# A change to a kernel

A Trainium2 kernel in raw Bass. Each change is traced through the code before it is run; then its result is given, and at the end why.

## The inputs

From the reference program:

~~~python
kernel_name = 'mk_gnn_resnorm_d4_gnn_r16_31a1ea'
~~~

The reference program's inputs, by name, type and shape:

~~~text
x: float32 [3125, 64]
src: int32 [103125]
dst: int32 [103125]
edge_attr_16: float32 [103125, 16]
edge_type_16: int32 [103125]
edge_type_4: int32 [103125]
edge_weight1: float32 [103125, 1]
L0_gnn_We: float32 [16, 64]
L0_gnn_be: float32 [64]
L0_gnn_W1: float32 [64, 64]
L0_gnn_b1: float32 [64]
L0_gnn_W2: float32 [64, 64]
L0_gnn_b2: float32 [64]
L1_gnn_We1: float32 [64, 128]
L1_gnn_as_e1: float32 [8, 16]
L1_gnn_ad_e1: float32 [8, 16]
L1_gnn_b_e1: float32 [128]
L1_gnn_bn1_g: float32 [128]
L1_gnn_bn1_b: float32 [128]
L1_gnn_We2: float32 [128, 256]
L1_gnn_as_e2: float32 [8, 32]
L1_gnn_ad_e2: float32 [8, 32]
L1_gnn_b_e2: float32 [32]
L1_gnn_Wd1: float32 [32, 128]
L1_gnn_as_d1: float32 [8, 16]
L1_gnn_ad_d1: float32 [8, 16]
L1_gnn_b_d1: float32 [128]
L1_gnn_bn2_g: float32 [128]
L1_gnn_bn2_b: float32 [128]
L1_gnn_Wd2: float32 [128, 512]
L1_gnn_as_d2: float32 [8, 64]
L1_gnn_ad_d2: float32 [8, 64]
L1_gnn_b_d2: float32 [64]
L2_gnn_W: float32 [4, 64, 64]
L2_gnn_b: float32 [4, 64]
L2_gnn_w_ih: float32 [192, 64]
L2_gnn_w_hh: float32 [192, 64]
L2_gnn_b_ih: float32 [192]
L2_gnn_b_hh: float32 [192]
L3_gnn_weight: float32 [16, 64, 64]
~~~

## The kernel

This version passes the check below. Parts that the changes do not touch are left out, as marked.

~~~python
from contextlib import ExitStack
import concourse.bass as bass
from concourse import mybir
ALU = mybir.AluOpType
ACT = mybir.ActivationFunctionType
AX = mybir.AxisListType.X
F32 = mybir.dt.float32
I32 = mybir.dt.int32
BF16 = mybir.dt.bfloat16
N, E, D = 3125, 103125, 64
NB = 25
NP = NB * 128
ACW = NP + 128
NS = 31
HALF = 50
NT = 806
NTP = 812
SP, SL = 116, 896
K = 13
# ... lines 20 to 25 left out
KG = 16
GR = [(c, min(KG, NT - c)) for c in range(0, NT, KG)]
NGR = len(GR)
SPL = 4064
class Sig:
    def __init__(self, sem, step=1):
        self.sem, self.step, self.sent, self.taken = sem, step, 0, 0
    def one(self):
        self.sent += self.step
        return self.sem, self.step
    def now(self):
        return self.sem, self.sent
# ... lines 38 to 40 left out
def build(nc, I, out):
    with ExitStack() as ctx:
# ... lines 43 to 52 left out
        ps = [ctx.enter_context(nc.psum_tensor(f"ps{i}", [128, 512], F32)) for i in range(8)]
        V, A, T = sig("dve_done"), sig("act_done"), sig("pe_done")
        t2v, t2a, a2v = sig("pe_for_dve"), sig("pe_for_act"), sig("act_for_dve")
# ... lines 56 to 58 left out
        ones = sb("ones", [1, 128])
# ... lines 60 to 65 left out
        xn = sb("xn", [128, NB, D])
        pool = sb("pool", [128, NP + 1600 + 18716])
        xT = pool[:, 0:NP]
        wl = pool[:, NP:NP + 1600]
        arena = pool[:, NP + 1600:NP + 1600 + 18716]
        ACC = sb("ACC", [128, 5 * SPL])
        acc4 = ACC[:, 0:4 * ACW].rearrange("p (i n) -> p i n", i=4)
        acc = acc4[:, 0, :]
# ... lines 74 to 83 left out
        onec = sb("onec", [128, 1])
# ... lines 85 to 87 left out
        node = sb("node", [128, NB], I32)
# ... lines 89 to 91 left out
        fpair = aux[:, 50:100].rearrange("p (b k) -> p b k", k=2)
# ... lines 93 to 101 left out
        cnt_d = dram("cnt_d", (NS << 21, 1), BF16)
        cnt4 = cnt_d.rearrange("(b p j c) o -> b p (j c o)", b=NS, p=128, c=128)
        key_d = dram("key_d", (SP, SL))
        flag_d = dram("flag_d", (4096, 2))
        cidx = arena[:, 17500:17500 + NT].bitcast(I32)
        cmul = arena[:, 10816:10816 + NT]
        cval = arena[:, 18306:18306 + 403].bitcast(BF16)
# ... lines 109 to 117 left out
        filled, flag0, flagged, counted = dsig("cnt_filled"), dsig("flag_zeroed"), dsig("flagged"), dsig("counted")
        counted_ready = sig("counts_ready")
# ... lines 120 to 123 left out
        mark = {}
# ... lines 125 to 143 left out
        def vector_carry(ends, back):
# ... lines 145 to 153 left out
            if back:
                v.tensor_tensor_scan(out=rv(cr[:, 0:SP - 1]), data0=rv(frow[0:1, 1, 1:SP]), data1=rv(er[:, 1:SP]),
                                     initial=0.0, op0=ALU.mult, op1=ALU.add).then_inc(*V.one())
            else:
                v.tensor_tensor_scan(out=cr[:, 1:SP], data0=frow[0:1, 0, 0:SP - 1], data1=er[:, 0:SP - 1],
                                     initial=0.0, op0=ALU.mult, op1=ALU.add).then_inc(*V.one())
# ... lines 160 to 304 left out
        def tensor_prep():
            t.wait_ge(*const.now())
            t.wait_ge(*mark["brow"])
            for i, (lo, hi) in enumerate(HALVES):
                mm = t.matmul(ps[i][:, 0:hi - lo], ones[0:1, 0:128], brow[:, lo:hi], start=True, stop=True)
            mm.then_inc(*t2v.one())
            t.wait_ge(*mark["cb"])
            for k in range(2):
                mm = t.transpose(ps[2][0:8, SP * k:SP * (k + 1)], cb[:, 8 * k:8 * k + 8], ident[0:SP, 0:SP])
# ... lines 314 to 321 left out
            for c0, m in ((0, 4), (4, 3)):
                for c in range(c0, c0 + m):
                    mm = t.transpose(ps[c0 // 4][:, SP * (c - c0):SP * (c - c0) + SP],
# ... lines 325 to 335 left out
        def sync_prep():
            s.dma_start(srcT[:, :], I["srcT"][:, :]).then_inc(*lists.one())
            s.dma_start(dstT[:, :], I["dstT"][:, :]).then_inc(*lists.one())
            s.dma_start(cst[:, :], I["cst"][:, :]).then_inc(*lists.one())
            s.dma_start(dst0[:, :], I["dst0"][:, :]).then_inc(*lists.one())
            s.dma_start(dstS, I["dstS"][:, :]).then_inc(*lists.one())
            s.dma_start(xn[:, :, :], I["x"].rearrange("(b p) f -> p b f", p=128)).then_inc(*lists.one())
            s.dma_start(xT[0:D, :], I["xT"][:, :]).then_inc(*lists.one())
            s.dma_start(srcS, I["srcS"][:, :]).then_inc(*srcs_in.one())
            s.dma_start(endT[:, :].bitcast(I32), I["dstN"][:, :]).then_inc(*next_in.one())
# ... lines 346 to 354 left out
        def vector_windows(gi):
            s0 = gi * K // 4 * 4
# ... lines 357 to 361 left out
        def vector_add_windows(gi, FA, o, added):
            regs = vector_windows(gi)
            for c, (k0, m) in enumerate(CHUNKS):
                bk = (NC_ * gi + c) % 6
                v.wait_ge(o["mm"].sem, NC_ * gi + c + 1)
                for i in range(m):
# ... lines 368 to 371 left out
                    add = v.tensor_tensor(out=win, in0=win, in1=ps[bk][0:FA, 128 * i:128 * i + 128], op=ALU.add)
                    add.then_inc(*(added.one() if i == m - 1 else V.one()))
        def gpsimd_gather(table, idx, gb, arrived, o):
            for gi in range(NG):
                b = gi % 2
                if gi >= 2:
                    g.wait_ge(o["mm"].sem, NC_ * (gi - 1))
                for k in range(K):
                    c = gi * K + k
                    g.indirect_dma_start(
                        out=gb[b][:, k, :], out_offset=None, in_=table,
                        in_offset=bass.IndirectOffsetOnAxis(ap=idx[:, c:c + 1], axis=0)).then_inc(*arrived[b].one())
        def vector_onehot(gi, oh, o):
            b = gi % 2
            if gi >= 2:
                v.wait_ge(o["mm"].sem, NC_ * (gi - 1))
# ... lines 388 to 390 left out
        def tensor_products(gi, msg, oh, FA, o, added):
            b = gi % 2
            for c, (k0, m) in enumerate(CHUNKS):
# ... lines 394 to 396 left out
                for i in range(m):
                    mm = t.matmul(ps[u % 6][0:FA, 128 * i:128 * i + 128], msg[:, k0 + i, :], oh[b][:, k0 + i, :],
                                  start=True, stop=True)
                mm.then_inc(*o["mm"].one())
# ... lines 401 to 409 left out
        def vector_layernorm():
# ... lines 411 to 415 left out
            v.tensor_reduce(out=mu, in_=xn[:, :, :], axis=AX, op=ALU.add).then_inc(*V.one())
# ... lines 417 to 419 left out
            v.tensor_tensor(out=xn[:, :, :], in0=xn[:, :, :], in1=br(mu), op=ALU.subtract).then_inc(*V.one())
            v.wait_ge(*V.now())
            v.tensor_tensor(out=sq, in0=xn[:, :, :], in1=xn[:, :, :], op=ALU.mult).then_inc(*V.one())
            v.wait_ge(*V.now())
            v.tensor_reduce(out=var, in_=sq, axis=AX, op=ALU.add).then_inc(*V.one())
# ... lines 425 to 430 left out
            v.tensor_tensor(out=xn[:, :, :], in0=xn[:, :, :], in1=br(rs), op=ALU.mult).then_inc(*V.one())
# ... lines 432 to 435 left out
        def vector_to_T():
            for j, b0 in enumerate(range(0, NB, 4)):
                nb = min(4, NB - b0)
                v.wait_ge(*t2v.next())
                v.tensor_copy(xT[0:D, 128 * b0:128 * (b0 + nb)], ps[j % 4][0:D, 0:128 * nb]).then_inc(*V.one())
                mark["toT", j] = V.now()
        def tensor_to_T():
            t.wait_ge(*mark["normed"])
            for j, b0 in enumerate(range(0, NB, 4)):
                nb = min(4, NB - b0)
                if j >= 4:
                    t.wait_ge(*mark["toT", j - 4])
                for b in range(b0, b0 + nb):
                    mm = t.transpose(ps[j % 4][0:D, 128 * (b - b0):128 * (b - b0) + 128], xn[:, b, :], ident[:, :])
                mm.then_inc(*t2v.one())
        def vector_add_transposed():
            for j, b0 in enumerate(range(0, NB, 8)):
                nb = min(8, NB - b0)
                v.wait_ge(*t2v.next())
                v.tensor_tensor(out=xn[:, b0:b0 + nb, :], in0=xn[:, b0:b0 + nb, :],
                                in1=ps[j % 4][:, 0:D * nb].rearrange("p (b f) -> p b f", f=D),
                                op=ALU.add).then_inc(*V.one())
        def tensor_add_transposed(src):
            for j, b0 in enumerate(range(0, NB, 8)):
                nb = min(8, NB - b0)
                for b in range(b0, b0 + nb):
                    mm = t.transpose(ps[j % 4][:, D * (b - b0):D * (b - b0) + D], src[0:D, 128 * b:128 * b + 128],
                                     ident[0:D, 0:D])
                mm.then_inc(*t2v.one())
        def norm_and_transpose():
            vector_layernorm()
            vector_to_T()
# ... lines 468 to 474 stand in the diff
        eam = sig("l0_edge_mm")
        o_m = 2 * K * 64 + 2 * K * 128
# ... lines 477 to 483 stand in the diff
            v.wait_ge(*V.now())
            v.wait_ge(*key_out.now())
            for j in range(2):
# ... lines 487 to 492 stand in the diff
                v.wait_ge(eam.sem, gi + 1)
                v.wait_ge(arrived_l0[b].sem, 16 * K * (gi // 2 + 1))
                if gi >= 2:
# ... lines 496 to 503 left out
                if gi < NGR:
                    vector_segments(gi)
                if gi:
                    vector_add_windows(gi - 1, 65, o_l0, added_l0)
            vector_add_windows(NG - 1, 65, o_l0, added_l0)
        def scalar_l0():
            a.wait_ge(*mark["l0_ready"])
            for gi in range(NG):
                b = gi % 2
                if gi >= 2:
                    a.wait_ge(o_l0["mm"].sem, NC_ * (gi - 1))
                a.wait_ge(*mark["l0_pre", gi])
                a.activation(mb[b][:, :, 0:64], gb0[b], ACT.Relu).then_inc(*o_l0["msg"].one())
        def tensor_l0():
            t.wait_ge(*w0.now())
            for gi in range(NG):
# ... lines 520 to 523 left out
                for k in range(K):
                    mm = t.matmul(ps[6 + k // 8][:, 64 * (k % 8):64 * (k % 8) + 64], ea[b][:, 128 * k:128 * k + 128],
                                  We, start=True, stop=True)
                mm.then_inc(*eam.one())
                t.wait_ge(o_l0["oh"].sem, gi + 1)
                t.wait_ge(o_l0["msg"].sem, gi + 1)
                tensor_products(gi, mb[b], oh0, 65, o_l0, added_l0)
        def sync_l0():
            s.dma_start(We[0:16, :], I["L0_gnn_We"][:, :]).then_inc(*w0.one())
            s.dma_start(We[16:17, :], I["L0_gnn_be"].unsqueeze(0)).then_inc(*w0.one())
# ... lines 534 to 540 stand in the diff
                b = gi % 2
                if gi >= 2:
                    s.wait_ge(eam.sem, gi - 1)
                s.dma_start(ea[b], I["eaT"][:, gi * K * 128:(gi + 1) * K * 128]).then_inc(*ea_in[b].one())
                sync_multiplicity(gi)
                sync_segments(gi)
        def gpsimd_l0():
            g.wait_ge(*lists.now())
            g.wait_ge(*mark["l0_ready"])
            gpsimd_gather(I["x"], srcT, gb0, arrived_l0, o_l0)
        vector_l0()
        scalar_l0()
        sync_l0()
        tensor_l0()
        gpsimd_l0()
        L = "L1_gnn_"
        gat_w = dsig("gat_w")
        def sync_weights(kin, C, W_in, as_in, ad_in):
            HC = 8 * C
            s.dma_start(wl[0:kin, 0:HC], W_in[:, :]).then_inc(*gat_w.one())
            for o, x in ((512, as_in), (1024, ad_in)):
# ... lines 562 to 570 stand in the diff
            mark["cum"] = V.now()
            v.wait_ge(*t2v.next())
            v.tensor_copy(start[:, :], ps[7][:, 0:NB]).then_inc(*V.one())
            mark["cum_copied"] = V.now()
            v.wait_ge(*V.now())
            v.tensor_scalar(first2[:, :], start[:, :], 7, None, ALU.logical_shift_right).then_inc(*V.one())
            v.tensor_copy(cval, cmul).then_inc(*counted_ready.one())
            v.wait_ge(*V.now())
            v.tensor_tensor(out=node[:, :], in0=node[:, :], in1=first2[:, :], op=ALU.add).then_inc(*V.one())
            v.wait_ge(*V.now())
            v.tensor_scalar(low[:, :], start[:, :], 127, None, ALU.bitwise_and).then_inc(*V.one())
            v.memset(fpair[:, :, 0:1], 1.0).then_inc(*V.one())
            v.wait_ge(*V.now())
            v.tensor_scalar(fpair[:, :, 1], low[:, :], 0.0, None, ALU.is_equal).then_inc(*V.one())
            v.scalar_tensor_tensor(out=start[:, :], in0=low[:, :], scalar=float(NTP), in1=first2[:, :], op0=ALU.mult,
                                   op1=ALU.add).then_inc(*V.one())
            mark["fslot"] = mark["start"] = V.now()
            for j, b0 in enumerate(range(0, NB, 8)):
                nb = min(8, NB - b0)
                v.wait_ge(*t2v.next())
                v.tensor_tensor(out=xn[:, b0:b0 + nb, :], in0=xn[:, b0:b0 + nb, :],
# ... lines 592 to 594 left out
        def scalar_l0_end():
            for i, (c, w) in enumerate(CHP):
                a.wait_ge(*t2a.next())
# ... lines 598 to 623 stand in the diff
        s.wait_ge(*mark["mlp", 3])
        sync_weights(64, 16, I[L + "We1"], I[L + "as_e1"], I[L + "ad_e1"])
        barrier()
        packed, eT, mxT = sig("gat_packed"), sig("gat_eT"), sig("gat_maxT")
        logit, prob, wready = sig("gat_logit"), sig("gat_prob"), sig("gat_weighted")
# ... lines 629 to 635 left out
        flag_in, slot_out = dsig("flag_in"), dsig("slot_out")
        scale_mm, scaled, turned, turn_out = sig("gat_scale_mm"), sig("gat_scaled"), sig("gat_turned"), sig("gat_turn_out")
        slot_hot, slot_mm, slot_add = sig("gat_slot_hot"), sig("gat_slot_mm"), sig("gat_slot_add")
# ... lines 639 to 659 stand in the diff
            s.dma_start(frs, flag_d[0:SPL, 0:1].rearrange("s o -> o s")).then_inc(*flag_in.one())
            s.dma_start(grs, flag_d[0:SPL, 1:2].rearrange("s o -> o s")).then_inc(*flag_in.one())
        def sync_slot_rows(gi):
# ... lines 663 to 669 left out
        def vector_slot_map(gi):
            if gi == 3:
                v.wait_ge(flag_in.sem, 32)
                v.tensor_tensor_scan(out=nrow, data0=onec[0:1, 0:1].to_broadcast([1, SPL]), data1=frs, initial=-1.0,
# ... lines 674 to 677 left out
            elif gi == 7:
                v.wait_ge(*V.now())
                v.tensor_copy(winS[:, 0:NS], nrow[:, 0:SW].rearrange("o (b c) -> o b c", c=128)[:, :, 0]).then_inc(*V.one())
# ... lines 681 to 686 left out
        def vector_slot_nodes():
            v.wait_ge(*t2v.next())
            v.tensor_copy(relS[:, 0:NS], ps[7][:, 0:NS]).then_inc(*V.one())
            v.wait_ge(*V.now())
            v.tensor_tensor(out=relS[:, 0:NS], in0=relS[:, 0:NS], in1=ps[6][:, 0:NS], op=ALU.subtract).then_inc(*V.one())
            v.wait_ge(*V.now())
        def tensor_slot_nodes():
            t.wait_ge(*tile_out.now())
            for b in range(NS):
                t.matmul(ps[7][:, b:b + 1], nrow[:, 128 * b:128 * b + 128], onec[0:1, 0:1], start=True, stop=True)
# ... lines 697 to 703 stand in the diff
            HC = 8 * C
            RW = HC + 8
            M, NPL, MX = PLANES[C]
            RS = M * NPL
# ... lines 708 to 713 stand in the diff
            dtb = dram(name + "_d", (NP, 8))
            hb = arena[:, 0:NB * RW].rearrange("p (b f) -> p b f", f=RW)
            pr = arena[0:kin, NB * RW:NB * RW + HC]
            wa = arena[0:kin, NB * RW + HC:NB * RW + HC + 16]
            CB = 512 // HC
            chunks = [(b0, min(CB, NB - b0)) for b0 in range(0, NB, CB)]
            sco = ps[4][:, 0:16 * NB].rearrange("p (b k) -> p b k", k=16)
            ini = small[:, 96:152].rearrange("p (j h) -> p j h", h=8)
            iniT = small[:, 152:208]
# ... lines 723 to 728 stand in the diff
                x.sent for x in (scale_mm, scaled, turned, turn_out, slot_hot, slot_mm, slot_add))
            g0 = [x.sent for x in gat_g]
            l0 = [x.sent for x in lists_g]
# ... lines 732 to 734 left out
            def sync_table():
                if layer == 0:
# ... lines 737 to 740 left out
                for b0, n in STORES:
                    for i, (c0, m) in enumerate(chunks):
                        if c0 < b0 + n and c0 + m > b0:
                            s.wait_ge(*mark["row_h", i])
                    s.dma_start(ht[128 * b0:128 * (b0 + n), :].rearrange("(b p) f -> p b f", p=128),
                                hb[:, b0:b0 + n, :]).then_inc(*tab.one())
# ... lines 747 to 750 left out
            def vector_table():
                v.wait_ge(*weights)
                v.wait_ge(*V.now())
                for k, vec in ((0, av), (1, dv)):
# ... lines 755 to 757 left out
                    v.tensor_reduce(out=wa[:, 8 * k:8 * k + 8], in_=pr.rearrange("p (h c) -> p h c", h=8),
                                    axis=AX, op=ALU.add).then_inc(*V.one())
                mark["wa"] = V.now()
                v.wait_ge(*t2v.next())
# ... lines 762 to 765 left out
                for i, (b0, n) in enumerate(chunks):
                    if i % 2:
                        v.wait_ge(*t2v.next())
# ... lines 769 to 774 left out
                if RS > RW + 8:
                    v.memset(gbr[:, :, RW:RS], 0.0).then_inc(*V.one())
                v.wait_ge(*t2v.next())
                v.tensor_copy(iniT, ps[4][:, 448:504]).then_inc(*V.one())
                v.wait_ge(*V.now())
            def scalar_table():
                for i, (b0, n) in enumerate(chunks):
                    if i % 2 == 0:
                        a.wait_ge(*t2a.next())
                        a.activation(hb[:, b0:b0 + n, 8:RW],
# ... lines 785 to 787 left out
            def tensor_table():
                t.wait_ge(*weights)
                t.wait_ge(*mark["wa"])
                for b in range(NB):
                    mm = t.matmul(ps[4][:, 16 * b:16 * b + 16], xT[0:kin, 128 * b:128 * b + 128], wa,
                                  start=True, stop=True)
                mm.then_inc(*t2v.one())
                for i, (b0, n) in enumerate(chunks):
                    if i >= 7:
                        t.wait_ge(*mark["row_h", i - 7])
                    for b in range(b0, b0 + n):
                        mm = t.matmul(ps[BK[i % 7]][:, HC * (b - b0):HC * (b - b0 + 1)], xT[0:kin, 128 * b:128 * b + 128],
                                      w, start=True, stop=True)
                    mm.then_inc(*(t2v if i % 2 else t2a).one())
                for i in range(max(len(chunks) - 7, 0), len(chunks)):
                    t.wait_ge(*mark["row_h", i])
                t.wait_ge(*mark["row_s"])
# ... lines 805 to 812 stand in the diff
                for b in range(NB):
                    if b == 8:
                        g.wait_ge(gat_d.sem, d0_ + 16)
                        for j in range(7):
                            g.indirect_dma_start(out=ini[:, j, :], out_offset=None, in_=dtb,
                                                 in_offset=bass.IndirectOffsetOnAxis(ap=dst0[:, j:j + 1], axis=0)
                                                 ).then_inc(*ini_in.one())
                    rows = min(128, N + 1 - 128 * b)
                    g.indirect_dma_start(
                        out=edge_d, out_offset=bass.IndirectOffsetOnAxis(ap=start[0:rows, b:b + 1], axis=0),
                        in_=sdn[0:rows, b, :], in_offset=None).then_inc(*gat_sc.one())
            RT = 32 if C == 64 else 48
            OHT = 24 if C == 64 else 32
# ... lines 826 to 857 left out
            def vector_edge_logits(gi):
# ... lines 859 to 863 left out
                v.tensor_tensor_scan(out=e, data0=sg[:, 0:128], data1=ps[7][0:r, 128:256], initial=iniT[0:r, gi:gi + 1],
# ... lines 865 to 870 left out
                v.tensor_tensor_scan(out=fw[0:r, :], data0=sg[:, 0:128], data1=e, initial=-BIG, op0=ALU.add,
                                     op1=ALU.max).then_inc(*V.one())
                v.wait_ge(*V.now())
                v.tensor_tensor_scan(out=rv(ml[0:r, :]), data0=rv(sg[:, 1:129]), data1=rv(fw[0:r, :]), initial=-BIG,
# ... lines 875 to 877 left out
            def vector_edge_weights(gi):
                b, (c, n) = gi % 2, GR[gi]
                rows = gbr[:, c % RT:c % RT + n, :]
                v.wait_ge(mxT.sem, mx0 + gi + 1)
                v.tensor_tensor(out=rows[:, :, 0:8], in0=ps[6][:, 0:8 * n].rearrange("p (k h) -> p k h", h=8),
                                in1=wsT[:, c:c + n].unsqueeze(2).to_broadcast([128, n, 8]), op=ALU.mult).then_inc(*V.one())
                v.tensor_tensor(out=rows[:, :, mxc:mxc + 8],
                                in0=ps[6][:, 128:128 + 8 * n].rearrange("p (k h) -> p k h", h=8),
                                in1=endT[:, c:c + n].unsqueeze(2).to_broadcast([128, n, 8]), op=ALU.mult).then_inc(*V.one())
# ... lines 887 to 895 stand in the diff
                vector_edge_onehot(*hs[0])
                vector_edge_logits(gi)
                if len(hs) > 1:
                    vector_edge_onehot(*hs[1])
            def vector_pass():
                vector_edge_prepare(0)
                for gi in range(NGR):
                    vector_edge_weights(gi)
                    if gi + 1 < NGR:
                        vector_edge_prepare(gi + 1)
                    if layer == 0:
# ... lines 907 to 912 left out
            def planes(tile):
                st, k = tile // S, tile % S
                if C == 16:
                    return [ps[2 * (st % R) + k // 2][0:M, 256 * (k % 2):256 * (k % 2) + 256]]
                if C == 32:
                    return [ps[2 * (st % R) + k][0:M, 0:384]]
                return [ps[2 * (st % R) + k][0:M, 0:512], ps[4 + st % R][0:M, 128 * k:128 * k + 128]]
            def scalar_slots(tile, reg):
# ... lines 921 to 929 left out
                if C == 64:
                    a.activation(win[:, 0:4, bass.ds(reg, 128)], pl[0].rearrange("p (i c) -> p i c", c=128),
                                 ACT.Copy).then_inc(*A.one())
                    a.activation(win[:, 4, bass.ds(reg, 128)], pl[1], ACT.Copy).then_inc(*(tile_out if last else A).one())
                else:
                    a.activation(win[:, 0:NPL, bass.ds(reg, 128)], pl[0].rearrange("p (i c) -> p i c", c=128),
                                 ACT.Copy).then_inc(*(tile_out if last else A).one())
            def scalar_pass():
                a.wait_ge(*mark["sums_zero"])
                scalar_exp(0)
                for gi in range(NGR):
                    c, n = GR[gi]
                    _, regs = nc.values_load_multi_w_load_instructions(
                        dstT[0:1, c:c + n], engines=[mybir.EngineType.Activation], min_val=0, max_val=N,
# ... lines 944 to 950 stand in the diff
                t.wait_ge(lists_g[b].sem, l0[b] + 32 * (gi // 2 + 1))
                t.transpose(ps[7][0:8 * n, 128:256], sdl[:, b, 0:8 * n], ident[:, :])
                t.wait_ge(packed.sem, pk0 + gi + 1)
                t.transpose(ps[7][0:8 * n, 0:128], sc[:, b, 0:8 * n], ident[:, :]).then_inc(*eT.one())
# ... lines 955 to 961 left out
            def tensor_tile(tile):
                if tile % 8 == 0:
                    t.wait_ge(wready.sem, wr0 + half_no[tile] + 1)
# ... lines 965 to 968 left out
                for i in range(NPL):
                    o = pl[i // 4][:, 128 * (i % 4):128 * (i % 4) + 128]
                    mm = t.matmul(o, gbr[:, tile % RT, M * i:M * i + M], oh, start=True, stop=True)
                if tile % S == S - 1 or tile == NT - 1:
                    mm.then_inc(*tile_mm.one())
            def tensor_pass():
                tensor_turn_scores(0)
# ... lines 976 to 986 stand in the diff
                for gi in range(NGR):
                    c0, n = GR[gi]
                    for c in range(c0, c0 + n):
                        if c >= RT and c % S == 0:
                            g.wait_ge(tile_mm.sem, tm0 + set_of(c - RT))
                        g.indirect_dma_start(
# ... lines 993 to 1004 stand in the diff
                if layer == 0:
                    for x in fseg_out:
                        s.wait_ge(*x.now())
                for gi in range(NGR):
# ... lines 1009 to 1013 left out
                    if layer == 0:
# ... lines 1015 to 1031 left out
            def sync_slots():
                s.wait_ge(*tile_mm.now())
                s.wait_ge(*wready.now())
                s.wait_ge(*slot_out.now())
                for j, o in ((1, negS), (0, conS), (2, lastS)):
                    s.dma_start(o, slot_d[j, 0:o.shape[1]].partition_broadcast(8)).then_inc(*slots_in.one())
                if dst is not None:
                    s.dma_start(small[0:C, 0:1], dst[1].unsqueeze(1)).then_inc(*gat_b.one())
                else:
                    for j, x in enumerate(bn):
                        s.dma_start(small[:, j:j + 1], x.unsqueeze(1)).then_inc(*bn_in.one())
# ... lines 1043 to 1080 left out
            def vector_merge():
# ... lines 1082 to 1084 left out
                for j in range(len(CHS) + 1):
# ... lines 1086 to 1092 left out
                    for b in blocks(j - 1):
                        if b >= 2:
                            v.wait_ge(slot_mm.sem, smm0 + b - 1)
# ... lines 1096 to 1101 left out
            def vector_slot_add(b):
# ... lines 1103 to 1107 left out
                v.wait_ge(slot_mm.sem, smm0 + b + 1)
# ... lines 1109 to 1112 left out
            def scalar_merge():
                for b in range(NS):
                    a.wait_ge(turned.sem, tn0 + b + 1)
                    if b >= 2:
                        a.wait_ge(slot_mm.sem, smm0 + b - 1)
                    a.activation(ybuf[b % 2][:, 0:nout], ps[3 + b % 2][:, 0:nout], ACT.Copy).then_inc(*turn_out.one())
            def tensor_node(b):
# ... lines 1120 to 1123 left out
                t.matmul(ps[5 + b % 2][0:nout, 0:128], ybuf[b % 2][:, 0:nout], shot[b % 2], start=True,
                         stop=True).then_inc(*slot_mm.one())
            def tensor_merge_slots():
# ... lines 1127 to 1129 left out
                for j in range(len(CHS) + 1):
                    if j < len(CHS):
                        c, w_ = CHS[j]
                        for i in range(NPL):
# ... lines 1134 to 1136 left out
                            t.matmul(ps[n % 3][0:M, 0:w_], hx[C][:, M * p:M * p + M], den[:, c:c + w_], start=True,
                                     stop=True).then_inc(*scale_mm.one())
                    for b in blocks(j - 1):
# ... lines 1140 to 1142 left out
                        for i in range(NPL):
                            mm = t.matmul(ps[3 + b % 2][:, 0:nout], A5[0:M, i, 128 * b:128 * b + 128],
                                          sel[C][0:M, nout * i:nout * i + nout], start=(i == 0), stop=(i == NPL - 1))
                        mm.then_inc(*turned.one())
                        if b:
                            tensor_node(b - 1)
                tensor_node(NS - 1)
            def vector_mean():
                if dst is not None:
                    v.wait_ge(gat_b.sem, b0_ + 16)
                    v.wait_ge(*slot_add.now())
                    v.tensor_scalar(dst[0][0:C, 0:NP], nsum[0:C, 0:NP], 0.125, small[0:C, 0:1], ALU.mult,
                                    ALU.add).then_inc(*V.one())
            vector_slots()
            sync_slots()
            scalar_shares()
# ... lines 1159 to 1164 stand in the diff
            barrier()
        def batchnorm():
            p = small[:, 0:8]
            part = small[:, 16:41]
            x = nsum[:, 0:N]
            o = xT[:, 0:N]
            def vector_bn():
# ... lines 1172 to 1174 left out
                v.tensor_reduce(out=part, in_=x.rearrange("p (b n) -> p b n", b=25), axis=AX,
                                op=ALU.add).then_inc(*V.one())
                v.wait_ge(*V.now())
                v.tensor_reduce(out=p[:, 3:4], in_=part, axis=AX, op=ALU.add).then_inc(*V.one())
# ... lines 1179 to 1185 left out
                v.tensor_reduce(out=part, in_=o.rearrange("p (b n) -> p b n", b=25), axis=AX,
                                op=ALU.add).then_inc(*V.one())
                v.wait_ge(*V.now())
                v.tensor_reduce(out=p[:, 4:5], in_=part, axis=AX, op=ALU.add).then_inc(*V.one())
# ... lines 1190 to 1196 left out
                v.memset(xT[:, N:NP], 0.0).then_inc(*V.one())
# ... lines 1198 to 1219 left out
        for dst_, src_ in ((ew, "ewT"), (idx16, "et16T")):
            s.dma_start(dst_, I[src_][:, :]).then_inc(*idx_in.one())
# ... lines 1222 to 1224 left out
        r_, z_, n_ = (gates[:, 512 * j:512 * (j + 1)].rearrange("p (a c) -> p a c", a=2) for j in range(3))
# ... lines 1226 to 1233 left out
        NR = len(ring)
        cnt_in = [dsig(f"cnt{j}_in") for j in range(NR)]
        half_mm, y_sum, merge_mm, win_add = sig("half_mm"), sig("slot_sum"), sig("merge_mm"), sig("window_add")
        def sync_l2_prep():
            s.dma_start(wc[0:D, :], I["L2_W"][:, :]).then_inc(*w2.one())
            s.dma_start(wc[D:D + 1, :], I["L2_gnn_b"].rearrange("t e -> (t e)").unsqueeze(0)).then_inc(*w2.one())
            s.dma_start(wih, I["L2_wih"][:, :]).then_inc(*w2.one())
            s.dma_start(whh, I["L2_whh"][:, :]).then_inc(*w2.one())
            s.dma_start(bih, I["L2_bih"][:, :]).then_inc(*w2.one())
            s.dma_start(bhh, I["L2_bhh"][:, :]).then_inc(*w2.one())
        def vector_l2_prep():
# ... lines 1245 to 1248 left out
            v.memset(xT[D:D + 1, :], 1.0).then_inc(*V.one())
# ... lines 1250 to 1259 left out
        def vector_block(b, width, per, base):
            hb, j = block_buffers(width), b % 4
            for i, c in enumerate(range(0, width, 512)):
                if (b + i) % 2:
                    v.wait_ge(*t2v.next())
# ... lines 1265 to 1279 left out
        def tensor_block(b, wts, kin, width, per):
            for i, c in enumerate(range(0, width, 512)):
# ... lines 1282 to 1285 left out
                t.matmul(ps[bank_of(b, i, per)][:, 0:w], xT[0:kin, 128 * b:128 * b + 128], wts[:, c:c + w], start=True,
                         stop=True).then_inc(*(t2v if (b + i) % 2 else t2a).one())
# ... lines 1288 to 1324 left out
        def tensor_gate(i):
# ... lines 1326 to 1331 left out
            for q, o in ((0, prz[0:D, 0:w]), (1, prz[0:D, 256:256 + w])):
                t.matmul(o, wih[:, 64 * q:64 * q + 64], x, start=True, stop=False)
                mm = t.matmul(o, whh[:, 64 * q:64 * q + 64], h, start=False, stop=True)
# ... lines 1335 to 1426 left out
        def tensor_counts(stp):
            t.wait_ge(row_low.sem, NB * (stp + 1))
            for b in range(NS):
                if b >= 2:
                    t.wait_ge(y_sum.sem, NS * stp + b - 1)
                for h in range(2):
                    u = 2 * (NS * stp + b) + h
                    t.wait_ge(cnt_in[u % NR].sem, 16 * (u // NR + 1))
                    for i in range(HALF):
                        j = HALF * h + i
                        mm = t.matmul(ps[b % 2][:, 0:192], ring[u % NR][:, i, :],
                                      table[:, j % NB, j // NB, :, :].rearrange("p k f -> p (k f)"),
                                      start=(j == 0), stop=(j == 2 * HALF - 1))
                    mm.then_inc(*half_mm.one())
# ... lines 1441 to 1443 left out
        def vector_window(stp, b, reg):
            v.wait_ge(merge_mm.sem, NS * stp + b + 1)
# ... lines 1446 to 1449 left out
        def vector_counts(stp):
            v.memset(acc[0:D, :], 0.0).then_inc(*V.one())
            v.wait_ge(*V.now())
            for b in range(NS + 1):
                if b < NS:
                    if b >= 2:
                        v.wait_ge(merge_mm.sem, NS * stp + b - 1)
                    v.tensor_tensor(out=hot[b % 2], in0=iota[:, :], in1=relS[:, b:b + 1].to_broadcast([128, 128]),
                                    op=ALU.is_equal).then_inc(*V.one())
                    v.wait_ge(half_mm.sem, 2 * (NS * stp + b + 1))
                    v.tensor_reduce(out=ysum[b % 2], in_=ps[b % 2][:, 0:192].rearrange("p (k f) -> p f k", k=3),
                                    axis=AX, op=ALU.add).then_inc(*y_sum.one())
# ... lines 1462 to 1529 left out
        s.dma_start(w3, I["L3_W"][:, :]).then_inc(*w3_in.one())
# ... lines 1531 to 1535 left out
        v.tensor_scalar(acc[0:D, 0:NP], acc[0:D, 0:NP], 0.0, None, ALU.max).then_inc(*V.one())
# ... lines 1537 to 1544 left out
        s.dma_start(out[0:24 * 128, :].rearrange("(b p) f -> p b f", p=128), xn[:, 0:24, :]).then_inc(*stored.one())
        s.dma_start(out[24 * 128:N, :], xn[0:N - 24 * 128, 24, :]).then_inc(*stored.one())
        s.wait_ge(*stored.now())
def kernel(**inputs):
# ... lines 1549 to 1556 left out
    def lay_t(v, fill=0):
        return pad(v, NT * 128, fill).reshape(NT, 128).T
    arr["srcT"] = lay_t(a["src"])
    dpad = np.concatenate([np.full(1, -1, a["dst"].dtype), pad(a["dst"], NGR * KG * 128 + 1, N)])
    rows = np.stack([dpad[t * 128:t * 128 + 130] for t in range(NGR * KG)])
    arr["dstR"] = np.repeat(rows.reshape(NGR, KG, 1, 130), 8, axis=2).reshape(NGR, 8 * KG, 130)
    nxt = rows[:NT, 2:].copy()
    nxt[:, 127] = -1
# ... lines 1565 to 1571 stand in the diff
    arr["cst"] = cst
    arr["dstT"] = lay_t(a["dst"], N)
    arr["et4S"] = pad(a["edge_type_4"], SP * SL).reshape(SP, SL)
# ... lines 1575 to 1580 left out
    arr["x"] = pad(a["x"], NP)
    arr["xT"] = arr["x"].T
    ea = pad(a["edge_attr_16"], NT * 128).T
    arr["eaT"] = np.concatenate([ea, np.ones((1, NT * 128), ea.dtype)])
# ... lines 1585 to 1600 left out
~~~

## The check

Each version is built for the chip and then run in the instruction-level simulator with its race detector on. The run must end, and the outputs must be finite and agree with the reference within bounds. A version can fail by a data race, a semaphore race, a deadlock, NaN or inf, wrong values, a read of memory that it has not written, or a refusal by the build. The simulator fills memory that was never written with NaN and refuses most reads of bytes that still belong to an earlier tile.

## Change 1, to the kernel above

~~~diff
--- before.py
+++ after.py
@@ -468,7 +468,7 @@
             scalar_layernorm()
             tensor_to_T()
         We, W1, W2 = wl[0:17, 0:64], wl[0:64, 64:128], wl[0:64, 128:192]
-        b1, b2 = wl[0:64, 192:193], wl[0:1, 200:264]
+        b1, b2 = wl[0:64, 192:193], wl[:, 200:264]
         w0 = dsig("w0_in")
         ea_in = [dsig("ea0_in"), dsig("ea1_in")]
         pre = sig("l0_pre")
@@ -477,7 +477,7 @@
         mb = [arena[:, o_m + j * K * 65:o_m + (j + 1) * K * 65].rearrange("p (k f) -> p k f", f=65) for j in range(2)]
         o_e = o_m + 2 * K * 65
         ea = [arena[0:17, o_e + j * K * 128:o_e + (j + 1) * K * 128] for j in range(2)]
-        deg, cum, onz = acc[64:65, 0:NP], xT[64:65, :], arena[64:65, 0:NP]
+        deg, cum, one64 = acc[64:65, 0:NP], xT[64:65, :], onec[64:65, 0:1]
         gb0, oh0 = pass_buffers(64)
         o_l0, added_l0, arrived_l0 = pass_signals("l0")
         def vector_l0():
@@ -487,6 +487,9 @@
                 v.memset(mb[j][:, :, 64:65], 1.0).then_inc(*V.one())
                 v.memset(fseg[j][:, 128:129], 0.0).then_inc(*V.one())
             mark["l0_ready"] = V.now()
+            v.wait_ge(*w0.now())
+            v.tensor_tensor(out=xn[:, :, :], in0=xn[:, :, :], in1=b2.unsqueeze(1).to_broadcast([128, NB, D]),
+                            op=ALU.add).then_inc(*V.one())
             for gi in range(NG):
                 b = gi % 2
                 vector_onehot(gi, oh0, o_l0)
@@ -534,7 +537,7 @@
             s.dma_start(W1, I["L0_gnn_W1"][:, :]).then_inc(*w0.one())
             s.dma_start(W2, I["L0_gnn_W2"][:, :]).then_inc(*w0.one())
             s.dma_start(b1, I["L0_gnn_b1"].unsqueeze(1)).then_inc(*w0.one())
-            s.dma_start(b2, I["L0_gnn_b2"].unsqueeze(0)).then_inc(*w0.one())
+            s.dma_start(b2, I["L0_gnn_b2"].partition_broadcast(128)).then_inc(*w0.one())
             s.wait_ge(*mark["l0_ready"])
             s.wait_ge(*zeroed.now())
             for gi in range(NG):
@@ -562,9 +565,7 @@
                 s.dma_start(wl[:, o:o + HC], x.rearrange("h c -> (h c)").partition_broadcast(128)).then_inc(*gat_w.one())
         def vector_l0_end():
             v.wait_ge(*added_l0.now())
-            v.memset(onz, 1.0).then_inc(*V.one())
-            v.wait_ge(*V.now())
-            v.tensor_tensor_scan(out=cum, data0=onz, data1=deg, initial=0.0, op0=ALU.mult,
+            v.tensor_tensor_scan(out=cum, data0=one64.to_broadcast([1, NP]), data1=deg, initial=0.0, op0=ALU.mult,
                                  op1=ALU.add).then_inc(*V.one())
             v.wait_ge(*V.now())
             v.tensor_tensor(out=cum, in0=cum, in1=deg, op=ALU.subtract).then_inc(*V.one())
@@ -598,26 +599,42 @@
                 a.activation(xT[0:D, c:c + w], ps[i % 2][0:D, 0:w], ACT.Gelu, bias=b1).then_inc(*A.one())
                 mark["gelu", i] = A.now()
         def tensor_l0_end():
-            t.wait_ge(*mark["cum"])
-            for b in range(NB):
-                mm = t.matmul(ps[7][:, b:b + 1], cum[:, 128 * b:128 * b + 128], onz[:, 0:1], start=True, stop=True)
-            mm.then_inc(*t2v.one())
-            t.wait_ge(*mark["cum_copied"])
+            t.wait_ge(*added_l0.now())
             for i, (c, w) in enumerate(CHP):
                 if i >= 2:
                     t.wait_ge(*mark["gelu", i - 2])
                 t.matmul(ps[i % 2][0:D, 0:w], W1, acc[0:D, c:c + w], start=True, stop=True).then_inc(*t2a.one())
+            t.wait_ge(*mark["cum"])
+            for b in range(NB):
+                mm = t.matmul(ps[7][:, b:b + 1], cum[:, 128 * b:128 * b + 128], one64, start=True, stop=True)
+            mm.then_inc(*t2v.one())
             t.wait_ge(*mark["gelu", len(CHP) - 1])
             for j, b0 in enumerate(range(0, NB, 8)):
                 nb = min(8, NB - b0)
                 if j >= 2:
                     t.wait_ge(*mark["mlp", j - 2])
                 for b in range(b0, b0 + nb):
-                    o = ps[2 + j % 2][:, D * (b - b0):D * (b - b0) + D]
-                    t.matmul(o, xT[0:D, 128 * b:128 * b + 128], W2, start=True, stop=False)
-                    mm = t.matmul(o, ones[0:1, 0:128], b2, start=False, stop=True)
+                    mm = t.matmul(ps[2 + j % 2][:, D * (b - b0):D * (b - b0) + D], xT[0:D, 128 * b:128 * b + 128], W2,
+                                  start=True, stop=True)
                 mm.then_inc(*t2v.one())
+        EARLY, BESIDE, MERGED, LATE = 25, 48, NS, 24
+        def scatter_counts(c0, c1):
+            for c in range(c0, c1):
+                g.indirect_dma_start(
+                    out=cnt_d, out_offset=bass.IndirectOffsetOnAxis(ap=cidx[:, c:c + 1], axis=0),
+                    in_=cval[:, c:c + 1], in_offset=None).then_inc(*counted.one())
+        def gpsimd_flags():
+            g.wait_ge(*flag0.now())
+            g.wait_ge(*mark["fslot"])
+            for b in range(NB):
+                g.indirect_dma_start(
+                    out=flag_d, out_offset=bass.IndirectOffsetOnAxis(ap=node[:, b:b + 1], axis=0),
+                    in_=fpair[:, b, :], in_offset=None).then_inc(*flagged.one())
+            g.wait_ge(*counted_ready.now())
+            g.wait_ge(*filled.now())
+            scatter_counts(0, EARLY)
         vector_l0_end()
+        gpsimd_flags()
         scalar_l0_end()
         tensor_l0_end()
         norm_and_transpose()
@@ -639,21 +656,7 @@
         A5 = ACC[:, :].rearrange("p (i n) -> p i n", i=5)
         CHS = [(c, min(512, SW - c)) for c in range(0, SW, 512)]
         nsum = pool[:, 16300:16300 + ACW]
-        def scatter_counts(c0, c1):
-            for c in range(c0, c1):
-                g.indirect_dma_start(
-                    out=cnt_d, out_offset=bass.IndirectOffsetOnAxis(ap=cidx[:, c:c + 1], axis=0),
-                    in_=cval[:, c:c + 1], in_offset=None).then_inc(*counted.one())
         frs, grs, nrow = (ACC[0:1, SPL * j:SPL * (j + 1)] for j in (2, 3, 4))
-        def gpsimd_flags():
-            g.wait_ge(*flag0.now())
-            g.wait_ge(*mark["fslot"])
-            for b in range(NB):
-                g.indirect_dma_start(
-                    out=flag_d, out_offset=bass.IndirectOffsetOnAxis(ap=node[:, b:b + 1], axis=0),
-                    in_=fpair[:, b, :], in_offset=None).then_inc(*flagged.one())
-            g.wait_ge(*counted_ready.now())
-            g.wait_ge(*filled.now())
         def sync_slot_map():
             s.wait_ge(flagged.sem, 16 * NB)
             s.wait_ge(*zeroed.now())
@@ -697,7 +700,7 @@
             mm = t.matmul(ps[6][:, 0:NS], ones[0:1, 0:128], nrow[:, 0:SW].rearrange("o (b c) -> o b c", c=128)[:, :, 0],
                           start=True, stop=True)
             mm.then_inc(*t2v.one())
-        PLANES = {16: (72, 2, 64), 32: (100, 3, 64), 64: (112, 5, 96)}
+        PLANES = {16: (72, 2, 64), 32: (100, 3, 64), 64: (106, 5, 96)}
         BK = (0, 1, 2, 3, 5, 6, 7)
         STORES = ((0, 8), (8, 8), (16, 8), (24, 1))
         def gat(name, kin, C, dst, following, bn):
@@ -708,6 +711,8 @@
             mxc = M * (NPL - 1) + MX
             nout = 128 if dst is None else C
             S, R = {16: (4, 3), 32: (2, 3), 64: (2, 2)}[C]
+            PIECE = 128 // C
+            TURN, BACK, EXP = (7, 15, 11) if C == 64 else (-1, 11, 7)
             w = wl[0:kin, 0:HC]
             av, dv = wl[:, 512:512 + HC], wl[:, 1024:1024 + HC]
             ht = dram(name + "_h", (NP, RW))
@@ -723,6 +728,7 @@
             ini_d = dram(name + "_ini", (896, 8))
             sdt_d = edge_d.rearrange("(e q) h -> e (q h)", e=128)
             layer = "abcd".index(name)
+            p0, p1 = EARLY + (BESIDE + MERGED) * layer, NT - BESIDE - MERGED - LATE
             tm0, to0, tq0 = tile_mm.sent, tile_oh.sent, tile_out.sent
             pk0, et0, mx0, lg0, pb0, wr0 = (x.sent for x in (packed, eT, mxT, logit, prob, wready))
             sc_0, sd_0, tn0, to_0, hot0, smm0, sad0 = (
@@ -805,8 +811,6 @@
                 t.wait_ge(ini_back.sem, ib0 + 16)
                 t.transpose(ps[4][:, 448:504], fw[0:56, :], ident[0:56, 0:56]).then_inc(*t2v.one())
             def gpsimd_table():
-                if layer == 0:
-                    gpsimd_flags()
                 g.wait_ge(*mark["scores"])
                 g.wait_ge(*mark["start"])
                 g.wait_ge(*zeroed.now())
@@ -887,9 +891,12 @@
                 v.wait_ge(*V.now())
                 for c1, m in halves(gi):
                     j = c1 - c
-                    gv = rows[:, j:j + m, 8:RW].rearrange("p k (h c) -> p k h c", h=8)
-                    v.tensor_tensor(out=gv, in0=gv, in1=rows[:, j:j + m, 0:8].unsqueeze(3).to_broadcast([128, m, 8, C]),
-                                    op=ALU.mult).then_inc(*wready.one())
+                    for q in range(j, j + m, PIECE):
+                        n_ = min(PIECE, j + m - q)
+                        gv = rows[:, q:q + n_, 8:RW].rearrange("p k (h c) -> p k h c", h=8)
+                        v.tensor_tensor(out=gv, in0=gv,
+                                        in1=rows[:, q:q + n_, 0:8].unsqueeze(3).to_broadcast([128, n_, 8, C]),
+                                        op=ALU.mult).then_inc(*(wready if q + n_ == j + m else V).one())
             def vector_edge_prepare(gi):
                 hs = halves(gi)
                 vector_edge_scores(gi)
@@ -944,7 +951,7 @@
                         skip_runtime_bounds_check_because="dstT is clamped to 0..N when it is loaded")
                     for k in range(n):
                         scalar_slots(c + k, regs[k])
-                        if k == 7 and gi + 1 < NGR:
+                        if k == min(EXP, n - 1) and gi + 1 < NGR:
                             scalar_exp(gi + 1)
             def tensor_turn_scores(gi):
                 b, (c, n) = gi % 2, GR[gi]
@@ -976,11 +983,13 @@
                 tensor_turn_back(0)
                 for gi in range(NGR):
                     c, n = GR[gi]
-                    if gi + 1 < NGR:
+                    if TURN < 0 and gi + 1 < NGR:
                         tensor_turn_scores(gi + 1)
                     for k in range(n):
                         tensor_tile(c + k)
-                        if k == 11 and gi + 1 < NGR:
+                        if k == TURN and gi + 1 < NGR:
+                            tensor_turn_scores(gi + 1)
+                        if k == BACK and gi + 1 < NGR:
                             tensor_turn_back(gi + 1)
             def gpsimd_pass():
                 g.wait_ge(*tab.now())
@@ -993,12 +1002,17 @@
                             out=gbr[:, c % RT, 0:RW], out_offset=None, in_=ht,
                             in_offset=bass.IndirectOffsetOnAxis(ap=srcT[:, c:c + 1], axis=0)).then_inc(*gat_g[gi % 3].one())
                         if layer == 3:
-                            scatter_counts(180 + 566 * c // NT, 180 + 566 * (c + 1) // NT)
+                            scatter_counts(p0 + (p1 - p0) * c // NT, p0 + (p1 - p0) * (c + 1) // NT)
                 g.wait_ge(*tile_out.now())
-                if layer < 3:
-                    scatter_counts(60 * layer, 60 * layer + 60)
-                else:
-                    scatter_counts(746, NT)
+                s0 = p0 if layer < 3 else p1
+                scatter_counts(s0, s0 + BESIDE)
+            def gpsimd_merge():
+                s0 = (p0 if layer < 3 else p1) + BESIDE
+                for b in range(NS):
+                    g.wait_ge(slot_mm.sem, smm0 + b + 1)
+                    scatter_counts(s0 + b, s0 + b + 1)
+                if layer == 3:
+                    scatter_counts(s0 + NS, NT)
             def sync_pass():
                 s.wait_ge(gat_sc.sem, sc0 + 16 * NB)
                 s.wait_ge(*tab.now())
@@ -1159,6 +1173,7 @@
             vector_merge()
             scalar_merge()
             tensor_merge_slots()
+            gpsimd_merge()
             vector_mean()
             for e in (v, a, t, g, s):
                 e.wait_ge(*slot_add.now())
@@ -1565,7 +1580,7 @@
     arr["dstN"] = nxt.T
     arr["dst0"] = pad(dpad[1::128], 896, N)[:896].reshape(7, 128).T
     cst = np.zeros((128, 1676), np.float32)
-    for o, q, c, m, n in ((0, 1004, 16, 72, 128), (144, 1260, 32, 100, 32), (444, 1356, 64, 112, 64)):
+    for o, q, c, m, n in ((0, 1004, 16, 72, 128), (144, 1260, 32, 100, 32), (444, 1356, 64, 106, 64)):
         f = np.arange(8 * c)
         cst[f // c, o + 8 + f] = 1
         cst[(8 + f) % m, q + n * ((8 + f) // m) + f % n] = 1
~~~

### Trace

1. The hunks in order:
- Hunk 1: `b2` becomes `wl[:, 200:264]`, 128 partitions.
- Hunk 2: `onz` (arena row 64) goes; `one64 = onec[64:65, 0:1]` comes.
- Hunk 3: in `vector_l0`, a wait on `w0` and an add of `b2` into `xn`.
- Hunk 4: the `b2` DMA becomes a `partition_broadcast(128)`.
- Hunk 5: the memset of `onz` goes; the scan takes `one64` broadcast.
- Hunk 6: `tensor_l0_end` reordered (ps[0..3], ps[7], t2a, t2v); bias matmul dropped; `EARLY, BESIDE, MERGED, LATE`; `scatter_counts` and `gpsimd_flags` moved earlier.
- Hunk 7: the old copies of those functions go.
- Hunk 8: `PLANES[64]` has M=106 in place of 112.
- Hunks 9-10: `PIECE`, `TURN/BACK/EXP`, `p0`, `p1`.
- Hunk 11: `gpsimd_flags` leaves `gpsimd_table`.
- Hunk 12: weight products cut into pieces, `wready` on the last.
- Hunks 13-14: exp and turn positions move.
- Hunks 15-16: scatter split; `gpsimd_merge` is called.
- Hunk 17: `cst` layout for M=106.

2. Columns of `wl`: We 0:64, W1 64:128, W2 128:192, b1 column 192, b2 200:264. No two overlap, and the wider `b2` adds partitions only. The layer 1 weights are stored into `wl` after `s.wait_ge(*mark["mlp", 3])`, and the add into `xn` is earlier on the vector queue. Closed for overlap.

3. The new add: `v.wait_ge(*w0.now())`, then `v.tensor_tensor(out=xn..., in1=b2.unsqueeze(1).to_broadcast([128, NB, D]), op=ALU.add)`. Shapes are [128, 25, 64] on both sides and the operands start on partition 0. Legal. Who writes `b2` first, and does the wait cover it? The writer is `s.dma_start(b2, I["L0_gnn_b2"].partition_broadcast(128)).then_inc(*w0.one())` in `sync_l0`.

4. The value waited for comes from `def now(self): return self.sem, self.sent`, and `sent` grows only when `one()` runs: `self.sent += self.step`. These are Python calls made while the kernel is being written. `w0 = dsig("w0_in")` is made just before these functions. The calls run `vector_l0()`, `scalar_l0()`, `sync_l0()`, `tensor_l0()`, `gpsimd_l0()`. At `vector_l0()` no `w0.one()` has been called; all six are in `sync_l0`, two calls later. So `w0.now()` gives (w0, 0), and the wait is met at once. `tensor_l0` makes the same call after `sync_l0` and gets the full count, six increments of the DMA step.

5. Could an earlier vector wait order the `b2` load anyway? The vector queue waits on `key_out.now()` before the memsets in `vector_l0`. That orders the key store, not the `w0` loads. The Trainium skill says DMA completion is not FIFO per issuing engine and that only the full completion count shows the data has landed. An earlier DMA's semaphore therefore says nothing about a later load. The loads precede `s.wait_ge(*mark["l0_ready"])` in the sync queue, so that wait does not hold them behind the vector engine either. No printed edge joins the DMA write of `wl[:, 200:264]` to the vector read. The later `t.wait_ge(*w0.now())` holds the tensor queue, which the add does not wait on. The suspicion stands: the read of `b2` and its write are unordered.

6. Should the read come first, the bytes would be whatever `wl` held, NaN if never written. Whether the load lands before the add depends on the length of the prep, and some of those lines are left out. The missing order holds on every schedule.

7. `one64`: the matmul has `cum` and `one64` both on partition 64, [1,128] against [1,1]. The scan's data0 and data1 both start at partition 64. The line that fills `onec` is left out; the allocation `sb("onec", [128, 1])` spans the row.

8. Reordered tensor end: ps[0] and ps[1] were used by the window products; the new `t.wait_ge(*added_l0.now())` is built after `vector_l0`, so its count is final, and it orders the overwrites and the reads of `acc`. The cum matmuls still raise t2v before the MLP groups do, so the vector's `t2v.next()` sequence still starts with cum. `counted_ready` and `mark["fslot"]` are set by `vector_l0_end()` before `gpsimd_flags()` is called. The increments of `filled` and `flag0` are in left-out lines.

9. Scatter ranges: 0..25 early; layer 0 starts at 25, 48 + 31 = 79 per layer, so layers 0 to 2 cover 25..262. Layer 3: p0 = 25 + 237 = 262, p1 = 806 - 48 - 31 - 24 = 703; in the pass 262..703, then 703..751, merge 751..782, last 782..806. All 806 once.

10. M=106: RS = 530, RW = 520, mxc = 424 + 96 = 520, and 520 + 8 = 528 fits in 530. The condition `RS > RW + 8` is 530 > 528, so columns 520:530 are zeroed. For `cst`, f = 511 gives 519 // 106 = 4, remainder 95, below 96; columns reach 1356 + 5*64 = 1676. Closed.

11. Pieces: C=16 gives PIECE 8, C=32 gives 4, C=64 gives 2. The last has `q + n_ == j + m`, so there is one `wready` per half as before. The earlier pieces precede it on the vector queue; completion of the last through the in-order engine covers the others.

12. Turns for C=64: groups with a successor have n = 16. Scores turn after tile 7, exp after tile 11, back-turn after tile 15. Logits of gi+1 need the turn after tile 7; the second one-hot half needs slots of tiles of gi already passed. Scalar drains tiles 8 to 11 before its exp, so tensor tiles up to 15 get their banks. No cycle appears in the printed lines.

13. `gpsimd_merge` waits `smm0 + b + 1` for b up to 30; `slot_mm` gets 31 increments per layer from `tensor_node(0..30)`, and those do not wait on the scatters in the printed lines. Closed.

14. Ranking: the unordered read of `b2` is met in layer 0, before any later place, and is certain by construction since the wait is for 0. NaN or an unwritten read is only possible, depending on timing. The forecast is a data race on `wl[:, 200:264]` between the sync DMA and the vector add.

Verdict before the run: it fails with a data race (chance of passing: 5 in 100).

### Result

The version failed with a data race.

~~~text
RaceCondition: Single-core race (core 0)
READ(pool) without proper synchronization with prior op WRITE(pool) that updates w0_in to 96, but this READ only waited on w0_in >= 0. The prior op is SDMA packets on HWDGE queue of SP (qSPDynamicHW) engines 0,1,2,3,4,5,6,7,8,9,10,11,12,13,14,15 (#19 on engine 0).
Prior Instruction I-9876 :  SP DMACopy out=[dt.float32@pool_set+3400:[[23516, 128], [1, 64]]] in=[dt.float32@i_L0_gnn_b2_set:[[0, 128], [1, 64]]] queue=qSPDynamicHW mode=Copy oob_is_err=True cce_op=AluOpType.bypass single_packet=False ant_dge_precooked=True  update:S[w0_in]+=16
Current Instruction I-206 : DVE TensorTensor wait:S[w0_in]>=0 out=[dt.float32@xn_set:[[1600, 128], [1, 1600]]] in=[dt.float32@xn_set:[[1600, 128], [1, 1600]], dt.float32@pool_set+3400:[[23516, 128], [0, 25], [1, 64]]] op=AluOpType.add  update:S[dve_done]++1
~~~

## Trying a fix

Step 4 found this fault: `w0.now()` in `vector_l0` is taken before `sync_l0` raises `sent`, hence `w0_in >= 0` on I-206 against I-9876, which brings `w0_in` to 96. The repair must wait for all six loads, 6 * 16; the patch writes the count out.

~~~diff
--- before.py
+++ after.py
@@ -488,5 +488,5 @@
                 v.memset(fseg[j][:, 128:129], 0.0).then_inc(*V.one())
             mark["l0_ready"] = V.now()
-            v.wait_ge(*w0.now())
+            v.wait_ge(w0.sem, 16 * 6)
             v.tensor_tensor(out=xn[:, :, :], in0=xn[:, :, :], in1=b2.unsqueeze(1).to_broadcast([128, NB, D]),
                             op=ALU.add).then_inc(*V.one())
~~~

The add now starts only when all six `w0` loads, `b2` last, have landed. `sync_l0` issues them before it waits for `mark["l0_ready"]`, and that mark precedes the new wait on the vector queue, so no cycle appears. `sync_l0` cannot simply be called first, since it reads that mark. What remains is a hidden second fault: `gpsimd_flags` now takes `filled.now()` and `flag0.now()` earlier, and their increments are likely, not certainly, already written. Chance of passing: 80 in 100.

The patched version passed the check.

The run confirms that the wait for 16 * 6 orders the add behind every `w0` load; no chip ran the patched version. This cures the fault and keeps the change. The add waits for all six loads, and the written count must follow any load added later. Moving wait and add into `vector_l0_end`, built after `sync_l0`, could be another place, but it was not tried. The forecast names a second fault at `filled` and `flag0`; that was a guess at left-out lines, and the passing run shows no such fault. No other hunk was tested alone.

## Why change 1 failed

The deciding rule is in the code: `now()` gives what `one()` has counted so far while the kernel is written, so the call order fixes the wait. The Trainium skill says engines run in parallel and meet only through semaphores, and that the full count shows landed DMA data; a chip has the same unordered read and could add stale bytes to `xn`. Before the change `b2` was read only by the tensor queue, behind its own wait in `tensor_l0`, built after `sync_l0`.

The trace in hindsight. The forecast before the run was right. Step 4 decided it, and step 5 rightly refused to borrow order from another DMA's semaphore. Step 12 rested on waits in left-out lines of `tensor_tile` and `scalar_slots`, step 7 left the fill of `onec` open, and step 8 left `filled` and `flag0` open. The patched version keeps all those lines, so its pass settles them for the check, not for a chip. Step 6's NaN or unwritten read was not shown by the run.

To carry over. When a change adds or moves a wait whose target is a counter read while the program is being written, check that the increments the wait must cover are counted before that read, or write the count out as the patch does; otherwise the wait is built for too low a value, here 0.
